# A change to a kernel

A Trainium2 kernel in raw Bass. Each change is traced through the code before it is run; then its result is given, and at the end why.

## The inputs

From the reference program:

~~~python
kernel_name = 'mk_conv_attn_hybrid_d2_conv_nchw96_2a633c'
~~~

The reference program's inputs, by name, type and shape:

~~~text
x: float32 [32, 96, 56, 56]
L0_conv_w1: float32 [576, 96, 1, 1]
L0_conv_g1: float32 [576]
L0_conv_b1: float32 [576]
L0_conv_w2: float32 [576, 1, 3, 3]
L0_conv_g2: float32 [576]
L0_conv_b2: float32 [576]
L0_conv_w3: float32 [96, 576, 1, 1]
L0_conv_g3: float32 [96]
L0_conv_b3: float32 [96]
L1_attn_w1: float32 [192, 96]
L1_attn_bn1_gamma: float32 [192]
L1_attn_bn1_beta: float32 [192]
L1_attn_bn1_mean: float32 [192]
L1_attn_bn1_var: float32 [192]
L1_attn_r: float32 [192, 192]
L1_attn_i: float32 [192, 192]
L1_attn_rb: float32 [192]
L1_attn_ib: float32 [192]
L1_attn_w2: float32 [96, 192]
L1_attn_bn2_gamma: float32 [96]
L1_attn_bn2_beta: float32 [96]
L1_attn_bn2_mean: float32 [96]
L1_attn_bn2_var: float32 [96]
L1_ffn_W1: float32 [384, 96]
L1_ffn_b1: float32 [384]
L1_ffn_W2: float32 [96, 384]
L1_ffn_b2: float32 [96]
~~~

## The kernel

This version passes the check below. Parts that the changes do not touch are left out, as marked.

~~~python
from contextlib import ExitStack
import numpy as np
import concourse.bass as bass
from concourse import mybir
ALU = mybir.AluOpType
ACT = mybir.ActivationFunctionType
AX = mybir.AxisListType
F32 = mybir.dt.float32
F16 = mybir.dt.float16
F8 = mybir.dt.float8e5
C = 96
PL = 576
GRP = 5
W = 56
TOK = W * W
PW = W + 2
ROWS = 8
CH = ROWS * W
NCH = TOK // CH
H = 192
HID = 384
MT = HID // 128
KH = W // 2 + 1
KP = 32
NJ = W // 2
TP = 2 * W
EPS = 1e-5
UN = PL // 64
SL = W // 2 + 1
QS = 7
QN = QS * W
# ... lines 32 to 37 stand in the diff
        return
    eng.wait_ge(sem, value)
def tables():
    n1, p2 = np.divmod(np.arange(TP), 2)
    k1 = np.arange(KH)
    t1 = np.zeros((TP, NJ, 2, 2, KP))
    t4 = np.zeros((2, 2, KP, NJ, W, 2))
    half = np.where((k1 == 0) | (k1 == KH - 1), 0.5, 1.0)[:, None]
    for j in range(NJ):
        for b in range(2):
            n = 56 * n1 + 2 * j + b
            th = 2 * np.pi * ((n[:, None] * k1[None]) % TOK) / TOK
            on = (p2 == b)[:, None]
            t1[:, j, b, 0, :KH] = np.cos(th) * on
            t1[:, j, b, 1, :KH] = -np.sin(th) * on
            n = 56 * np.arange(W) + 2 * j + b
            th = 2 * np.pi * ((k1[:, None] * n[None]) % TOK) / TOK
            t4[b, 0, :KH, j, :, b] = np.cos(th) * half
            t4[b, 1, :KH, j, :, b] = -np.sin(th) * half
    k2 = np.arange(W)
    n2 = 2 * np.arange(NJ)[None, :] + np.arange(2)[:, None]
    th = 2 * np.pi * ((n2[:, :, None] * k2) % W) / W
    co, si = np.cos(th) / W, np.sin(th) / W
    g2 = np.zeros((2, 2, NJ, 2, W))
    g2[:, 0, :, 0], g2[:, 0, :, 1] = co, -si
    g2[:, 1, :, 0], g2[:, 1, :, 1] = si, co
    g3 = np.zeros((2, W, 2, 2, NJ))
    ct, st = co.transpose(2, 0, 1), si.transpose(2, 0, 1)
# ... lines 66 to 78 left out
def build(nc, x4, cw1, g1, b1, cw2, g2, b2, cw3, g3, b3, aw1, bn1g, bn1b, bn1m, bn1v, ar, ai, arb, aib,
# ... lines 80 to 85 left out
    z2_d = nc.dram_tensor("z2_scratch", (NP, 4, 128, 9, 2 * QN), F32, kind="Internal").ap()
    z3_d = nc.dram_tensor("z3_scratch", (NB, C, TOK), F32, kind="Internal").ap()
    t_d = nc.dram_tensor("t_scratch", (NB, C, TOK), F32, kind="Internal").ap()
    a_d = nc.dram_tensor("a_scratch", (NB, 128, NJ, H), F32, kind="Internal").ap()
    c_d = nc.dram_tensor("c_scratch", (NB, KP, 4, NJ, C), F32, kind="Internal").ap()
    keep = ExitStack()
    with keep:
        def sb(name, shape, dt=F32, ctx=keep):
            return ctx.enter_context(nc.sbuf_tensor(name, shape, dt))
        def sem(name, ctx=keep):
            return ctx.enter_context(nc.semaphore(name))
# ... lines 97 to 103 left out
        fq1 = sb("fq1", [C, HID], F8)
        fq2 = sb("fq2", [128, MT, C], F8)
        fqb1 = sb("fqb1", [128, MT])
        fqb2 = sb("fqb2", [C, 1])
        epsc = sb("epsc", [128, 1])
        early = keep.enter_context(ExitStack())
        ident = sb("ident", [128, 128], ctx=early)
        ones = sb("ones", [C, 128], ctx=early)
        t1e = sb("t1e", [C, 640], ctx=early)
        w3T = sb("w3T", [128, GRP, C], ctx=early)
        w2t = sb("w2t", [128, UN, 9], ctx=early)
        lane = sb("lane", [128, 34], ctx=early)
        alpha = sb("alpha", [128, 3], ctx=early)
        bnp1 = sb("bnp1", [128, 2, UN], ctx=early)
        bnp = sb("bnp", [128, 2, GRP], ctx=early)
        bnp3 = sb("bnp3", [C, 2], ctx=early)
        s1 = sb("s1", [128, 2, UN], ctx=early)
        s1m = sb("s1m", [128, 2, 2, UN], ctx=early)
        s2 = sb("s2", [128, 2, GRP], ctx=early)
        def bn_finish(dve, link, mean, var, gamma, beta, al, out_s, out_b, tmp, s_var, s_std, base):
            link(nc.vector.tensor_scalar(tmp[0], var, al, al, ALU.mult, ALU.mult))
            nc.vector.tensor_scalar(tmp[0], tmp[0], EPS, None, ALU.add).then_inc(s_var, 1)
            dve.wait_ge(s_std, base + 1)
            link(nc.vector.reciprocal(tmp[1], tmp[0]))
            link(nc.vector.tensor_tensor(tmp[1], tmp[1], gamma, ALU.mult))
            link(nc.vector.tensor_scalar(out_s, tmp[1], al, None, ALU.mult))
            link(nc.vector.tensor_tensor(tmp[1], mean, out_s, ALU.mult))
# ... lines 131 to 139 stand in the diff
        ldx = [sem(f"conv_x_loaded{m}", pre) for m in range(2)]
        xhi_ready = sem("xhi_written", pre)
        xlo_ready = sem("xlo_written", pre)
# ... lines 143 to 158 stand in the diff
            flat = [sb(f"flat{k}", [C, n], ctx=st) for k, n in enumerate((PL, 9 * PL // C, PL))]
            flat_abs = sb("flat_abs", [C, PL], ctx=st)
            flat_m = sb("flat_m", [C, PL], ctx=st)
            rows = sb("rows", [C, 3], ctx=st)
            thr = sb("thr", [128, 3, 2], ctx=st)
            low = sb("low", [128, GRP * C], ctx=st)
            w3e = sb("w3e", [C, 640], ctx=st)
            w2n = sb("w2n", [128, UN, 9], ctx=st)
            aw1n = sb("aw1n", [C, 2, C + 1], ctx=st)
            abn = sb("abn", [C, 2, 4], ctx=st)
            abn2 = sb("abn2", [C, 4], ctx=st)
            aw2n = sb("aw2n", [C, 256], ctx=st)
            w2qt = sb("w2qt", [128, C], ctx=st)
            asc = sb("asc", [C, 3, 1], ctx=st)
            fw1n = sb("fw1n", [128, MT, C], ctx=st)
            fw2n = sb("fw2n", [C, HID], ctx=st)
            fbn = sb("fbn", [128, MT + 1], ctx=st)
            fb8 = sb("fb8", [128, MT + 1], F8, ctx=st)
            ps = [st.enter_context(nc.psum_tensor(f"sps{k}", [128, 512], F32)) for k in range(4)]
            s_ld = sem("setup_loads", st)
            s_sch = sem("setup_chain", st)
            s_rows = sem("rows_ready", st)
            s_tot = sem("totals_ready", st)
            s_svar = sem("setup_var", st)
            s_sstd = sem("setup_std", st)
            s_tin = sem("transpose_inputs", st)
            s_tout = sem("transposed", st)
# ... lines 186 to 190 left out
            for t in range(4):
                loads.append((w1n[:, t, :], cw1.rearrange("p c a b -> p (c a b)")[128 * t:128 * t + 128, :]))
                for k, v in enumerate((g2, b2)):
                    loads.append((bnp[:, k, t:t + 1], col(v)[128 * t:128 * t + 128, :]))
            for h in range(2):
                rows_h = slice(64 * h, 64 * h + 64)
                loads.append((w1n[rows_h, 4, :], cw1.rearrange("p c a b -> p (c a b)")[512:576, :]))
                for k, v in enumerate((g2, b2)):
                    loads.append((bnp[rows_h, k, 4:5], col(v)[512:576, :]))
                loads.append((aw1n[:, h, 0:C], aw1[C * h:C * h + C, :]))
                for k, v in enumerate((bn1g, bn1b, bn1m, bn1v)):
                    loads.append((abn[:, h, k:k + 1], col(v)[C * h:C * h + C, :]))
            for q in range(4):
                quad = slice(32 * q, 32 * q + 32)
                loads.append((w2n[quad, :, :], cw2.rearrange("(u g c) a h w -> g c u (a h w)", g=2, c=32)[q // 2]))
                for k, v in enumerate((g1, b1)):
# ... lines 207 to 213 left out
            for k, v in enumerate((bn2g, bn2b, bn2m, bn2v)):
# ... lines 215 to 217 left out
            for k, v in enumerate((ar, ai)):
# ... lines 219 to 222 left out
            for k, v in enumerate((arb, aib)):
# ... lines 224 to 232 left out
            turns = [(w1n[:, t, :], 128, C, t1e[:, 128 * t:128 * t + 128]) for t in range(GRP)]
# ... lines 234 to 238 left out
            def totals_tensor(pe, k):
                pe.wait_ge(s_rows, k + 1)
                bank, cols = (ps[0], rows[:, 0:1]) if k % 2 == 0 else (ps[1], rows[:, 1:3])
                nc.tensor.matmul(bank[:, 0:1 + k % 2], ones[:, :], cols, start=True, stop=True).then_inc(s_tot, 1)
            def turn_tensor(pe, n):
                src, p, f, dst = turns[n]
# ... lines 245 to 248 left out
                nc.tensor.transpose(ps[2 + n % 2][0:f, 0:p], src, ident[0:p, 0:p]).then_inc(s_tout, 1)
# ... lines 250 to 255 left out
            def setup_vector(dve):
# ... lines 257 to 270 left out
                for k, n in enumerate((C * PL, 9 * PL, C * PL)):
# ... lines 272 to 274 left out
                    nc.vector.tensor_reduce(rows[:, 0:1], flat_abs[:, 0:f], AX.X, ALU.add).then_inc(s_rows, 1)
# ... lines 276 to 279 left out
                    link(nc.vector.tensor_reduce(rows[:, 1:2], flat_m[:, 0:f], AX.X, ALU.add))
                    link(nc.vector.tensor_tensor(flat_m[:, 0:f], flat_m[:, 0:f], flat_abs[:, 0:f], ALU.mult))
                    nc.vector.tensor_reduce(rows[:, 2:3], flat_m[:, 0:f], AX.X, ALU.add).then_inc(s_rows, 1)
                    dve.wait_ge(s_tot, 2 * k + 2)
                    link(nc.vector.tensor_scalar(low[:, 0:1], ps[1][:, 0:1], 1.0, None, ALU.max))
                    link(nc.vector.reciprocal(low[:, 1:2], low[:, 0:1]))
                    link(nc.vector.tensor_tensor(alpha[:, k:k + 1], ps[1][:, 1:2], low[:, 1:2], ALU.mult))
                def ternary(dst, src, p, n, k):
                    link(nc.vector.tensor_scalar(low[0:p, 0:n], src, thr[0:p, k, 1:2], None, ALU.is_lt))
                    link(nc.vector.scalar_tensor_tensor(out=dst, in0=src, scalar=thr[0:p, k, 0:1], in1=low[0:p, 0:n],
                                                        op0=ALU.is_gt, op1=ALU.subtract))
# ... lines 291 to 293 left out
                ternary(w2t[:, :, :].rearrange("p t c -> p (t c)"), w2v, 128, UN * 9, 1)
# ... lines 295 to 297 left out
                for h in range(2):
# ... lines 299 to 304 left out
                    link(nc.vector.tensor_scalar(aw1n[:, h, 0:C], aw1n[:, h, 0:C], asc[:, 2, :], None, ALU.subtract))
                    link(nc.vector.tensor_tensor(asc[:, 2, :], m, asc[:, 1, :], ALU.mult))
                    link(nc.vector.tensor_tensor(aw1n[:, h, C:C + 1], b, asc[:, 2, :], ALU.subtract))
# ... lines 308 to 312 left out
                link(nc.vector.tensor_tensor(w2shift[:, :], b, asc[:, 2, :], ALU.subtract))
# ... lines 314 to 317 left out
                nc.vector.tensor_copy(low[0:1, 0:1], fbn[0:1, 0:1]).then_inc(s_tin, 1)
                for n, (src, p, f, dst) in enumerate(turns):
# ... lines 320 to 324 left out
                for q in range(2):
                    rows_q = slice(64 * q, 64 * q + 64)
# ... lines 327 to 332 left out
            t1d = sb("t1d", [C, 2 * UN, 2, 32], ctx=st)
            prod = sb("prod", [C, PL], ctx=st)
            prodd = sb("prodd", [C, 2 * UN, 2, 32], ctx=st)
            gtmp = [sb(f"gtmp{k}", [128, UN], ctx=st) for k in range(4)]
            tps = [st.enter_context(nc.psum_tensor(f"tps{k}", [TP, 4, 128], F32)) for k in range(2)]
            gps = [st.enter_context(nc.psum_tensor(f"gps{k}", [C, 512], F32)) for k in range(2)]
            yps = ps[0:2]
            ld = [sem(f"x_loaded{m}", st) for m in range(2)]
            turned = sem("x_turned", st)
            copied = sem("xT_copied", st)
            s_gacc = sem("gram_added", st)
            xt_used = sem("xT_used", st)
            s_ch = sem("gram_chain", st)
            s_init = sem("gram_init", st)
            s_y = sem("gy_done", st)
            s_prod = sem("prod_ready", st)
            s_q = sem("sums_done", st)
            s_var = sem("bn1_var", st)
            s_std = sem("bn1_std", st)
            block = st.enter_context(nc.Block())
            NG = NJ // 4
            @block.sync
            def _(sp):
                sp.dma_start(ident[:, :], ident_d).then_inc(s_ident, 16)
                for n in range(NB):
                    if n >= 2:
                        sp.wait_ge(turned, (n - 1) * NG)
                    sp.dma_start(xa[:, n % 2, :], x[n]).then_inc(ld[n % 2], 16)
                    if n >= 1:
                        for dst, src in loads[10 * n - 10:10 * n]:
                            sp.dma_start(dst, src, allow_slow_non_contiguous=True).then_inc(s_ld, 16)
# ... lines 364 to 369 stand in the diff
                        n = i * (2 * NG) + NG * m
                        if g < NG:
                            if g == 0:
                                pe.wait_ge(ld[m], i * 16 + 16)
                            wait_count(pe, copied, n + g - 1)
                            for k in range(4):
                                at = (4 * g + k) * TP
                                ins = nc.tensor.transpose(tps[g % 2][:, k, 0:C], xa[:, m, at:at + TP], ident[0:C, 0:C])
                            ins.then_inc(turned, 1)
                        if g >= 1:
                            pe.wait_ge(copied, n + g)
                            for k in range(4):
                                b = (g - 1) % 2
                                ins = nc.tensor.matmul(gps[m][:, 0:C + 1], xT[:, b, k, 0:C], xT[:, b, k, :],
                                                       start=(i == 0 and g == 1 and k == 0),
                                                       stop=(i == NP - 1 and g == NG and k == 3))
                            ins.then_inc(xt_used, 1)
                        setup_tensor(pe, (2 * i + m) * (NG + 1) + g)
            @block.tensor
            def _(pe):
                pe.wait_ge(s_ident, 16)
                for i in range(NP):
                    gram_tensor(pe, i)
                for step in range(NB * (NG + 1), 130 + len(turns)):
                    setup_tensor(pe, step)
                pe.wait_ge(s_gacc, 1)
                for k, (a, n) in enumerate(((0, 512), (512, 64))):
                    nc.tensor.matmul(yps[k][0:C, 0:n], gacc[:, 0:C], t1e[:, a:a + n], start=True, stop=True).then_inc(s_y, 1)
                pe.wait_ge(s_prod, 1)
                for u in range(UN):
# ... lines 400 to 402 left out
                    ins = nc.tensor.matmul(yps[0][:, UN + u:UN + u + 1], both, ones[:, 0:1], start=True, stop=True)
                ins.then_inc(s_q, 1)
            def gram_scalar(act, i):
                for m in range(2):
                    for g in range(NG):
# ... lines 408 to 410 left out
                        nc.scalar.activation(xT[:, g % 2, :, 0:C], tps[g % 2][:, :, 0:C], ACT.Copy).then_inc(copied, 1)
            @block.scalar
            def _(act):
                act.wait_ge(s_init, 1)
                for i in range(NP):
                    gram_scalar(act, i)
                    if i == min(5, NP - 1):
                        for k, v in enumerate((abn[:, :, 3:4], abn2[:, 3:4])):
                            act.wait_ge(s_svar, k + 1)
                            nc.scalar.activation(v, v, ACT.Sqrt).then_inc(s_sstd, 1)
                for c in range(NCH):
                    xhi_scalar(act, 0, 0, c)
                act.wait_ge(s_var, 1)
                nc.scalar.activation(gtmp[0][:, :], gtmp[0][:, :], ACT.Sqrt).then_inc(s_std, 1)
            @block.gpsimd
            def _(pool):
                for c in range(NCH):
                    xlo_pool(pool, 0, 0, c)
            @block.vector
            def _(dve):
                chain = [0]
                def link(ins):
                    chain[0] += 1
                    ins.then_inc(s_ch, 1)
                    dve.wait_ge(s_ch, chain[0])
                nc.vector.memset(xT[:, :, :, C:C + 1], 1.0).then_inc(s_init, 1)
                setup_vector(dve)
                for y in range(2):
                    link(nc.vector.tensor_copy(t1d[:, :, y, :], t1e[:, 0:PL].rearrange("p (q c) -> p q c", c=32)))
                tap_chain = [0]
                def tap_link(ins):
                    tap_chain[0] += 1
# ... lines 443 to 449 stand in the diff
                tap_link(nc.vector.tensor_scalar(wv[:, 0, 1, :, :], w[:, :, 0, :], odd, None, ALU.mult))
                tap_link(nc.vector.tensor_scalar(wv[:, 1, 0, :, :], w[:, :, 2, :], even, None, ALU.mult))
                tap_link(nc.vector.tensor_scalar(wv[:, 1, 1, :, :], w[:, :, 2, :], odd, None, ALU.mult))
                tap_link(nc.vector.scalar_tensor_tensor(out=wv[:, 0, 0, :, :], in0=w[:, :, 1, :], scalar=odd,
                                                    in1=wv[:, 0, 0, :, :], op0=ALU.mult, op1=ALU.add))
                tap_link(nc.vector.scalar_tensor_tensor(out=wv[:, 1, 1, :, :], in0=w[:, :, 1, :], scalar=even,
                                                    in1=wv[:, 1, 1, :, :], op0=ALU.mult, op1=ALU.add))
                one = lane[:, 0:32].unsqueeze(1).broadcast_to([128, UN * 3, 32])
                for da in range(2):
                    for y in range(2):
                        to = taps[:, :, da, :, y, :]
                        v = wv[:, da, y, :, :].unsqueeze(3).broadcast_to([128, UN, 3, 32])
                        nc.vector.tensor_tensor(to, one.rearrange("p (u x) c -> p u x c", u=UN), v,
                                                ALU.mult).then_inc(s_taps, 1)
                dve.wait_ge(xt_used, NB * NG)
                link(nc.vector.tensor_copy(gacc[:, :], gps[0][:, 0:C + 1]))
                nc.vector.tensor_tensor(gacc[:, :], gacc[:, :], gps[1][:, 0:C + 1], ALU.add).then_inc(s_gacc, 1)
                for k, (a, n) in enumerate(((0, 512), (512, 64))):
                    dve.wait_ge(s_y, k + 1)
                    link(nc.vector.tensor_tensor(prod[:, a:a + n], t1e[:, a:a + n], yps[k][0:C, 0:n], ALU.mult))
                v = prod[:, :].rearrange("p (q c) -> p q c", c=32)
                link(nc.vector.tensor_copy(prodd[:, :, 0, :], v))
                nc.vector.tensor_copy(prodd[:, :, 1, :], v).then_inc(s_prod, 1)
                dve.wait_ge(s_q, 1)
                mean, var = gtmp[2][:, :], gtmp[3][:, :]
                link(nc.vector.tensor_scalar(mean, yps[0][:, 0:UN], 1.0 / COUNT, None, ALU.mult))
                link(nc.vector.tensor_scalar(var, yps[0][:, UN:2 * UN], 1.0 / COUNT, None, ALU.mult))
                link(nc.vector.tensor_tensor(gtmp[0][:, :], mean, mean, ALU.mult))
                link(nc.vector.tensor_tensor(var, var, gtmp[0][:, :], ALU.subtract))
# ... lines 479 to 484 left out
        with st:
            hhi = sb("hhi", [128, 3, SL, PW], F16, ctx=st)
            hlo = sb("hlo", [128, 3, SL, PW], F16, ctx=st)
            z2 = sb("z2", [128, 3, 2, 2, QN], ctx=st)
            stats = sb("stats", [128, NP, 2 * UN, 24], ctx=st)
            mvs = sb("mvs", [128, 2, UN, 2, 2], ctx=st)
            mv = sb("mv", [128, UN, 2, 2], ctx=st)
            mvt = sb("mvt", [128, GRP, 2], ctx=st)
            gtmp = [sb(f"ctmp{k}", [128, GRP], ctx=st) for k in range(2)]
            c1 = st.enter_context(nc.psum_tensor("c1ps", [128, 4, 512], F32))
            dw = st.enter_context(nc.psum_tensor("dwps", [128, 2, 2, 512], F32))
            c1_full = sem("conv1_done", st)
            h_ready = sem("h32_written", st)
            hi_ready = sem("hi_written", st)
            lo_ready = sem("lo_written", st)
            dw_full = sem("depthwise_done", st)
            za_done = sem("z2_first_copied", st)
            zd_done = sem("z2_second_copied", st)
            s_stat = sem("z2_stats", st)
            stz = [sem(f"z2_stored{k}", st) for k in range(3)]
            s_settled = sem("conv_settled", st)
            s_ch = sem("conv_chain", st)
            s_aggr = sem("z2_stats_gathered", st)
            s_mix = sem("mix_in", st)
            s_mixed = sem("mix_done", st)
            s_var = sem("bn2_var", st)
            s_std = sem("bn2_std", st)
            block = st.enter_context(nc.Block())
            NV = 2 * UN
            NN = NP * NV
            def store_z2(sp, i, v):
                n = i * NV + v
                sp.wait_ge(za_done, n + 1)
                sp.wait_ge(zd_done, n + 1)
                m, u = v // UN, v % UN
                p, slot = (64 * m, 8) if u == UN - 1 else (64 * (u % 2), 4 * m + u // 2)
                for q in range(4):
                    dst = z2_d[i, q, p:p + 64, slot, :].rearrange("(g c) x -> c g x", g=2)
                    src = z2[32 * q:32 * q + 32, v % 3, :, :, :].rearrange("p g r x -> p g (r x)")
# ... lines 524 to 529 stand in the diff
                        sp.dma_start(xin[:, m, :], x[2 * i + 2 + m]).then_inc(ldx[m], 16)
                    if v >= 2:
                        store_z2(sp, i, v - 2)
                    elif before:
                        store_z2(sp, i - 1, NV + v - 2)
            @block.sync
            def _(sp):
                conv_sync(sp, 0, False, True)
                for i in range(1, NP - 1):
                    conv_sync(sp, i, True, True)
                conv_sync(sp, NP - 1, True, False)
                for v in (NV - 2, NV - 1):
# ... lines 542 to 567 stand in the diff
                pe.wait_ge(hi_ready, n + 1)
                pe.wait_ge(lo_ready, n + 1)
                for r in range(2):
                    wait_count(pe, (za_done, zd_done)[r], n)
                    pe.sem_inc(s_settled, 1)
                    k = 0
                    for part in (hhi, hlo):
                        for da in range(2):
                            for dx in range(3):
                                for g in range(2):
                                    half = slice(64 * g, 64 * g + 64)
                                    for j in range(2):
                                        a0 = QS * (2 * r + j) + da
                                        ins = nc.tensor.matmul(
                                            dw[64 * j:64 * j + 64, r, g, 0:QN],
                                            taps[half, u, da, dx, :, :].rearrange("p y c -> p (y c)"),
                                            part[half, s, a0:a0 + QS, dx:dx + W], start=(k == 0), stop=(k == 11))
                                k += 1
                    ins.then_inc(dw_full, 1)
            def conv_tensor(pe, i, before):
                for v in range(NV):
                    conv1_tensor(pe, i, v)
                    if v >= 2:
                        depthwise(pe, i, v - 2)
                    elif before:
                        depthwise(pe, i - 1, NV + v - 2)
# ... lines 594 to 599 stand in the diff
                for v in (NV - 2, NV - 1):
                    depthwise(pe, NP - 1, v)
                pe.wait_ge(s_mix, 1)
                for q in range(4):
                    o = c1[32 * q:32 * q + 32, 0, :]
                    n = UN // 2 + 1 - q // 2
                    nc.tensor.matmul(o[:, 0:2 * n], lane[:, 0:32], mv[:, q // 2::2, q % 2, :], start=True, stop=True)
                    if q >= 2:
                        ins = nc.tensor.matmul(o[:, 2 * n:2 * n + 2], lane[:, 0:32], mv[:, UN - 1, q % 2, :],
# ... lines 609 to 615 stand in the diff
                wait_count(act, stz[v % 3], (i * (NV // 3) + v // 3) * 64)
                wait_count(act, s_stat, (n - 2) * 4)
                nc.scalar.activation(z2[:, v % 3, :, 0, :], dw[:, 0, :, 0:QN], ACT.Copy).then_inc(za_done, 1)
            def conv_scalar(act, i, before, more):
                for v in range(NV):
# ... lines 621 to 632 stand in the diff
                                             ).then_inc(h_ready, 1)
                    split = split_of(i, v, more)
                    if split is not None:
                        xhi_scalar(act, *split)
                    if v >= 2:
                        copy_first(act, i, v - 2)
                    elif before:
                        copy_first(act, i - 1, NV + v - 2)
            @block.scalar
            def _(act):
                act.wait_ge(s_zero, 1)
                conv_scalar(act, 0, False, True)
                for i in range(1, NP - 1):
                    conv_scalar(act, i, True, True)
                conv_scalar(act, NP - 1, True, False)
                for v in (NV - 2, NV - 1):
                    copy_first(act, NP - 1, v)
                act.wait_ge(s_var, 1)
                nc.scalar.activation(gtmp[0][:, :], gtmp[0][:, :], ACT.Sqrt).then_inc(s_std, 1)
            def conv_pool(pool, i, more):
                for v in range(NV):
                    n = i * NV + v
                    split = split_of(i, v, more)
                    if split is not None:
                        xlo_pool(pool, *split)
                    pool.wait_ge(hi_ready, n + 1)
                    wait_count(pool, dw_full, (n - 2) * 2)
                    to, h, hi = (q[:, v % 3, :, :].rearrange("p a b -> p (a b)") for q in (hlo, h32, hhi))
                    nc.gpsimd.tensor_tensor(to, h, hi, ALU.subtract).then_inc(lo_ready, 1)
            @block.gpsimd
# ... lines 663 to 667 left out
            def take_stats(dve, i, v, r):
                dve.wait_ge((za_done, zd_done)[r], i * NV + v + 1)
                for g in range(2):
                    at = 12 * g + 6 * r
                    nc.vector.bn_stats(stats[:, i, v, at:at + 6], z2[:, v % 3, g, r, :]).then_inc(s_stat, 1)
            def copy_second(dve, i, v):
                dve.wait_ge(dw_full, (i * NV + v) * 2 + 2)
                wait_count(dve, stz[v % 3], (i * (NV // 3) + v // 3) * 64)
                nc.vector.tensor_copy(z2[:, v % 3, :, 1, :], dw[:, 1, :, 0:QN]).then_inc(zd_done, 1)
            LAST = 3
            EARLY = NP - LAST
            gathered = [(u, g) for u in range(UN) for g in range(2)]
            def gather_early(dve, u, g):
                dve.wait_ge(s_stat, EARLY * NV * 4)
                nc.vector.bn_aggr(mvs[:, 0, u, g, :], stats[:, 0:EARLY, u:u + UN + 1:UN, 12 * g:12 * g + 12]
                                  ).then_inc(s_aggr, 1)
            def gather_late(dve, u, g):
                dve.wait_ge(s_stat, (NN - UN + u + 1) * 4)
                nc.vector.bn_aggr(mvs[:, 1, u, g, :], stats[:, EARLY:NP, u:u + UN + 1:UN, 12 * g:12 * g + 12]
                                  ).then_inc(s_aggr, 1)
            def gather(dve, i, v):
# ... lines 689 to 692 left out
                u = v - UN - 3
# ... lines 694 to 696 left out
            def conv_vector(dve, i, before):
                for v in range(NV):
                    n = i * NV + v
                    late = (i, v - 2) if v >= 2 else (i - 1, NV + v - 2) if before else None
                    if late is not None:
                        take_stats(dve, *late, 0)
                    dve.wait_ge(h_ready, n * 3 + 3)
                    wait_count(dve, dw_full, (n - 2) * 2)
                    to, h = (q[:, v % 3, :, :].rearrange("p a b -> p (a b)") for q in (hhi, h32))
                    nc.vector.tensor_copy(to, h).then_inc(hi_ready, 1)
                    if late is not None:
# ... lines 708 to 711 left out
            def _(dve):
# ... lines 713 to 724 left out
                for u in range(NV - UN - 3, UN):
                    for g in range(2):
                        gather_late(dve, u, g)
                dve.wait_ge(s_aggr, 4 * UN)
                sq = wv[:, :, :, :, :].rearrange("p a b u x -> p (a b u x)")[:, 0:4 * UN]
# ... lines 730 to 736 left out
                link(nc.vector.tensor_scalar(mvt[:, :, :].rearrange("p t k -> p (t k)"), c1[:, 0, 0:2 * GRP], 0.25 * LAST / NP,
                                             None, ALU.mult))
                link(nc.vector.tensor_tensor(gtmp[0][:, :], mvt[:, :, 0], mvt[:, :, 0], ALU.mult))
                link(nc.vector.tensor_tensor(gtmp[0][:, :], mvt[:, :, 1], gtmp[0][:, :], ALU.subtract))
# ... lines 741 to 743 left out
        pre.close()
        st = ExitStack()
        with st:
            QC = TOK // 4
            z2m = sb("z2m", [128, 4, 9, QC], ctx=st)
            hl = sb("h2_split", [128, 2, 2, 2, 2, QC], F16, ctx=st)
            w3h = sb("w3h", [128, 2, C], F16, ctx=st)
# ... lines 751 to 768 left out
            def load_quarter(sp, i, q):
                for m, slots in enumerate((slice(0, 4), slice(4, 9))):
                    sp.dma_start(z2m[:, q, slots, :], z2_d[i, q, :, slots, :]).then_inc(ldm[q][m], 16)
            def store_half(sp, i, h):
                sp.wait_ge(z3_ready, (i * 2 + h + 1) * 8)
                for m in range(2):
                    to = z3_d[2 * i + m].rearrange("c (a h x) -> h c a x", a=2, h=2)[h]
                    sp.dma_start(to, z3[:, h, m, :, :]).then_inc(stz[h], 16)
# ... lines 777 to 794 left out
            def project_scalar(act, i):
                for q in range(4):
                    for m in range(2):
                        act.wait_ge(ldm[q][m], i * 16 + 16)
                        for t in (2, 3, 0, 1):
                            v = z2m[:, q, 4 * m + t, :]
                            nc.scalar.activation(v, v, ACT.Relu, bias=s2[:, 1, t:t + 1], scale=s2[:, 0, t:t + 1]
                                                 ).then_inc(h2_ready, 1)
                    v = z2m[:, q, 8, :]
                    nc.scalar.activation(v, v, ACT.Relu, bias=s2[:, 1, 4:5], scale=s2[:, 0, 4:5]).then_inc(h2_ready, 1)
# ... lines 805 to 810 left out
            def split_views(n, m):
                h32 = z2m[:, n % 4, 4 * m + 2:4 * m + 4, :].rearrange("p t x -> p (t x)")
                hi, lo = (hl[:, n % 2, k, m, :, :].rearrange("p t x -> p (t x)") for k in range(2))
                return h32, hi, lo
            @block.gpsimd
            def _(pool):
                for n in range(4 * NP):
                    for m in range(2):
                        pool.wait_ge(hi_ready, 2 * n + m + 1)
                        wait_count(pool, p_full, 4 * n - 4)
                        h32, hi, lo = split_views(n, m)
                        nc.gpsimd.tensor_tensor(lo, h32, hi, ALU.subtract).then_inc(lo_ready, 1)
            def project_tensor(pe, i):
                for c in range(NQ):
                    n, first = i * 4 + c // 2, c % 2 == 0
                    cols = slice(c % 2 * QN, c % 2 * QN + QN)
                    banks = [pps[(2 * c + m) % 8][:, 0:QN] for m in range(2)]
                    for m in range(2):
# ... lines 829 to 831 left out
                        for t in range(2):
                            nc.tensor.matmul(banks[m], w3T[:, t, :], z2m[:, c // 2, 4 * m + t, cols],
# ... lines 834 to 836 left out
                    for m in range(2):
                        half = slice(64 * m, 64 * m + 64)
                        nc.tensor.matmul(banks[m], w3T[half, 4, :], z2m[half, c // 2, 8, cols], start=False, stop=False)
                    for m in range(2):
# ... lines 841 to 843 left out
                        for t in range(2):
                            for k in range(2):
                                ins = nc.tensor.matmul(banks[m], w3h[:, t, :], hl[:, n % 2, k, m, t, cols],
# ... lines 847 to 853 left out
            def split_vector(dve, n, m):
                dve.wait_ge(h2_ready, n * 9 + 4 * m + 2)
                wait_count(dve, p_full, 4 * n - 4)
                h32, hi, lo = split_views(n, m)
                nc.vector.tensor_copy(hi, h32).then_inc(hi_ready, 1)
            def project_vector(dve, i):
                for c in range(NQ):
# ... lines 861 to 863 left out
                    for m in range(2):
# ... lines 865 to 869 left out
                        to = z3[:, h, m, c % 2, :].rearrange("p (a b) -> p a b", b=W)[:, o:o + 2 * QS - 1:2, :]
                        nc.vector.tensor_copy(to, bank[:, 0:QN].rearrange("p (a b) -> p a b", b=W)
                                              ).then_inc(z3_ready, 1)
                        nc.vector.bn_stats(stats[:, i, m, c * 6:c * 6 + 6], bank[:, 0:QN]).then_inc(s_stat, 1)
# ... lines 874 to 896 left out
PLACES = {'load_in': (0, 143, 286, 429, 571, 714, 863),
# ... lines 898 to 952 left out
def tokens_stage(nc, st, NB, x, out, z3_d, t_d, a_d, c_d, t1_d, t4_d, g2_d, g3_d, mean_w, s3, w1a, w2p, w2q, w2shift,
                 diag, fq1, fq2, fqb1, fqb2, epsc):
    def sb(name, shape, dt=F32):
        return st.enter_context(nc.sbuf_tensor(name, shape, dt))
    def sem(name):
        return st.enter_context(nc.semaphore(name))
# ... lines 959 to 964 left out
    xin = sb("x_tok", [C, 3, CH])
    y = sb("y", [C + 1, 2, NJ, W, 2])
# ... lines 967 to 973 left out
    sp_t = sb("s_plus", [128, 2, 2, 8, W])
    dm_t = sb("d_minus", [128, 2, 2, 8, W])
    im_t = sb("imag_scaled", [128, 2, 8, W])
# ... lines 977 to 987 left out
    h16 = sb("h16", [128, 2, MT, CH], F16)
    hq = sb("hq", [128, 2, MT, CH], F8)
    o16 = sb("o16", [C, 4, CH], F16)
    onat = sb("onat", [C, W, W])
    WB, SB, X, CB, OB, L0, L1 = [
        st.enter_context(nc.psum_tensor(f"bank_{k}", [128, n, 512], F32))
# ... lines 994 to 1000 left out
        sem(k) for k in ("ln1_squared", "ln1_sums", "ln1_mean2", "ln1_var", "ln1_var_max", "ln1_std", "ln1_row"))
    w1_full, rt_done, h_done, s1_full, a_done = (
        sem(k) for k in ("w1_done", "rstd_tokens", "h_done", "stage1_done", "a_copied"))
# ... lines 1004 to 1006 left out
        sem(k) for k in ("spectrum", "spectrum_scaled", "sum_real", "diff_real", "sum_imag", "diff_imag", "relu_plus",
                         "z_done"))
# ... lines 1009 to 1013 left out
        sem(k) for k in ("ln2_squared", "ln2_sums", "ln2_mean", "ln2_mean2", "ln2_var", "ln2_var_max", "ln2_std",
                         "ln2_rstd"))
    bm_full, xc_done, br_full, yq_done = (sem(k) for k in ("mean_spread", "centred", "rstd_spread", "normed"))
    f1_full, h16_done, hb_done, hq_done, f2_full, o_done, ob_done, out_done, st_out = (
        sem(k) for k in ("mlp1_done", "mlp1_copied", "mlp1_biased", "mlp1_quantised", "mlp2_done", "mlp2_copied",
                         "mlp2_biased", "out_done", "out_stored"))
# ... lines 1020 to 1023 left out
    at = PLACES
    def here(s, name, live):
        return [(at[name].index(s + NT * lag), lag) for lag in range(len(live))
                if live[lag] and s + NT * lag in at[name]]
# ... lines 1028 to 1042 left out
    def load_in(sp, n, c):
        wait_count(sp, y_done, n * NCH + max(c - 2, 0))
        cols = slice(c * CH, c * CH + CH)
        sp.dma_start(zin[:, c % 3, :], z3_d[n, :, cols]).then_inc(ld_in[c % 3], 16)
        sp.dma_start(xin[:, c % 3, :], x[n, :, cols]).then_inc(ld_in[c % 3], 16)
    def load_row(sp, f, par, r):
# ... lines 1049 to 1051 left out
        for q, c in enumerate(cs):
            row = y[C:C + 1, par, 4 * c:4 * c + 4, :, :].rearrange("p j a b -> p (j a b)")
            sp.dma_start(row, va[32 * q:32 * q + 1, :]).then_inc(ld_row, 16)
    def load_b(sp, f, k):
# ... lines 1056 to 1061 left out
        src = a_d[f, 4 * k0:4 * (k0 + n)].rearrange("(k q) j c -> (q j) k c", q=4)
        sp.dma_start(bt[:, k0:k0 + n, :], src).then_inc(ld_b[k], 16)
    def store_c(sp, m, k):
        sp.wait_ge(c_done, m * 8 + 2 * k + 2)
        to = c_d[m, 8 * k:8 * k + 8].rearrange("k q j c -> (q j) k c")
        sp.dma_start(to, cc[:, k % 2, :, :]).then_inc(st_c[k % 2], 16)
    def load_d(sp, m, k):
# ... lines 1069 to 1071 left out
        src = c_d[m, 8 * k:8 * k + 8].rearrange("k q j c -> (k q) j c")
        sp.dma_start(d[32 * k:32 * k + 32, :, :], src).then_inc(ld_d, 16)
    def load_t(sp, b, c):
# ... lines 1075 to 1077 left out
        cols = slice(c * CH, c * CH + CH)
        sp.dma_start(tb[:, cols], t_d[b, :, cols]).then_inc(ld_t if c < NCH - 1 else ld_t6, 16)
# ... lines 1080 to 1118 left out
    def mean1_tensor(pe, f, par, r):
# ... lines 1120 to 1123 left out
        for q, c in enumerate(chunks_of(r)):
            rows = y[0:C, par, 4 * c:4 * c + 4, :, :].rearrange("p j a b -> p (j a b)")
            nc.tensor.matmul(L0[32 * q:32 * q + 32, 0, 0:CH], mean_w[:, 0:32], rows, start=True, stop=True)
    def square1_tensor(pe, f, r):
        pe.wait_ge(sq1_done, f * 2 + r + 1)
        for q, c in enumerate(chunks_of(r)):
            ins = nc.tensor.matmul(L1[32 * q:32 * q + 32, 0, 0:CH], mean_w[:, 0:32], sq[:, q, :], start=True, stop=True)
        ins.then_inc(sum1_full, 1)
    def mean2_tensor(pe, b, r):
# ... lines 1133 to 1140 left out
        for q, c in enumerate(chunks_of(r)):
            nc.tensor.matmul(L0[32 * q:32 * q + 32, 0, 0:CH], mean_w[:, 0:32], tb[:, c * CH:c * CH + CH],
                             start=True, stop=True)
    def square2_tensor(pe, b, r):
        pe.wait_ge(sq2_done, b * 2 + r + 1)
        for q, c in enumerate(chunks_of(r)):
            ins = nc.tensor.matmul(L1[32 * q:32 * q + 32, 0, 0:CH], mean_w[:, 0:32], sq[:, q, :], start=True, stop=True)
        ins.then_inc(sum2_full, 1)
    def spread_tensor(pe, b, p, rows, full):
        for c in pair_of(p):
            r, q = c // 4, c % 4
            ins = nc.tensor.matmul(LL[c % 2][0:C, 0, 0:CH], row1[32 * q:32 * q + 1, :], rows[32 * q:32 * q + 1, r, :],
# ... lines 1153 to 1195 left out
    def w2_tensor(pe, m, u):
        pe.wait_ge(z_done, m * 12 + 2 * (2, 2, 3, 3, 5, 5, 6, 6)[u])
        wait_count(pe, c_done, m * 8 + u)
        for j, k1 in enumerate(ks_of(u)):
# ... lines 1200 to 1279 left out
    def scaled_scalar(act, m, g):
        wide, k0, n = XG[g]
        re = xs[:, 0:n, 0:W]
# ... lines 1283 to 1288 left out
        nc.scalar.activation(im_t[:, g % 2, 0:n, :], xs[:, 0:n, W:TP], ACT.Copy,
                             scale=diag[:, wide, 0:1]).then_inc(ace_done, 1)
    def relu_scalar(act, m, g):
# ... lines 1292 to 1295 left out
        nc.scalar.activation(v, v, ACT.Relu).then_inc(r_done, 1)
    def h16_scalar(act, b, k):
# ... lines 1298 to 1301 left out
        nc.scalar.activation(h16[:, c % 2, q, :], LL[k % 2][:, 0, 0:CH], ACT.Copy).then_inc(h16_done, 1)
    def o16_scalar(act, b, c):
        act.wait_ge(f2_full, b * NCH + c + 1)
        wait_count(act, out_done, b * NCH + c - min(c, 3))
        nc.scalar.activation(o16[:, c % 4, :], OB[0:C, 0, 0:CH], ACT.Copy).then_inc(o_done, 1)
# ... lines 1307 to 1314 left out
    def squares1_scalar(act, f, par, r):
# ... lines 1316 to 1320 left out
        rows = y[0:C, par, 4 * cs[0]:4 * cs[-1] + 4, :, :].rearrange("p j a b -> p (j a b)")
        to = sq[:, 0:len(cs), :].rearrange("p q c -> p (q c)")
        nc.scalar.activation(to, rows, ACT.Square).then_inc(sq1_done, 1)
    def squares2_scalar(act, b, r):
# ... lines 1325 to 1332 left out
        to = sq[:, 0:len(cs), :].rearrange("p q c -> p (q c)")
        nc.scalar.activation(to, tb[:, cs[0] * CH:(cs[-1] + 1) * CH], ACT.Square).then_inc(sq2_done, 1)
# ... lines 1335 to 1339 left out
    def mean2_scalar(act, b, r):
# ... lines 1341 to 1343 left out
        nc.scalar.activation(mrow[0:w, r, :], L0[0:w, 0, 0:CH], ACT.Copy).then_inc(mr_done, 1)
        wait_count(act, var2_done, b * 2 + r)
        nc.scalar.activation(m2b[0:w, :], L0[0:w, 0, 0:CH], ACT.Square).then_inc(m2_done, 1)
    def a_scalar(act, f, par, g):
# ... lines 1348 to 1355 left out
        nc.scalar.activation(a[:, (par + p) % 2, k:k + 2, :],
                             SB[:, 0, 0:2 * H].rearrange("p (b c) -> p b c", b=2), ACT.Copy).then_inc(a_done, 1)
    def h_scalar(act, f, g):
        act.wait_ge(rt_done, f * NG + g + 1)
        wait_count(act, s1_full, f * NG + g - 1)
        for e in range(2):
            nc.scalar.activation(h[:, g % 2, e * H:e * H + H], WB[0:TP, 0, e * (H + 1):e * (H + 1) + H], ACT.Relu,
                                 scale=rt[:, g % 2, e, :]).then_inc(h_done, 1)
    def bn3_scalar(act, n, c):
        k, per = c % 3, 3 if c % 3 == 0 else 2
# ... lines 1366 to 1399 left out
    def prep_pool(pool, n, par, c):
# ... lines 1401 to 1404 left out
        to = y[0:C, par, :, ROWS * c:ROWS * c + ROWS, :].rearrange("p j a b -> p a j b")
        v, xv = (q[:, c % 3, :].rearrange("p (a j b) -> p a j b", a=ROWS, b=2) for q in (zin, xin))
        nc.gpsimd.tensor_tensor(to, v, xv, ALU.add).then_inc(y_done, 1)
    def imag_pool(pool, m, g):
# ... lines 1409 to 1413 left out
        nc.gpsimd.tensor_tensor(v, v, im, ALU.subtract).then_inc(sd_done, 1)
    def out_pool(pool, b, c):
# ... lines 1416 to 1418 left out
        to = onat[:, :, 8 * c:8 * c + 8].rearrange("p a (j b) -> p j a b", b=2)
        v, o = (q.rearrange("p (j a b) -> p j a b", j=4, b=2) for q in (tb[:, c * CH:c * CH + CH], o16[:, c % 4, :]))
        nc.gpsimd.tensor_tensor(to, v, o, ALU.add).then_inc(out_done, 1)
# ... lines 1422 to 1432 left out
    def real_vector(dve, m, g):
# ... lines 1434 to 1436 left out
        im = xs[:, 0:n, W:TP]
# ... lines 1438 to 1442 left out
    def fold_vector(dve, m, g):
# ... lines 1444 to 1448 left out
        to = zq if wide else zp[:, k0 // 8 % 2, :, :]
        for k, op in ((0, ALU.add), (1, ALU.subtract)):
            nc.vector.scalar_tensor_tensor(out=to[:, 0:n, W * k:W * k + W], in0=dm_t[:, g % 2, k, 0:n, :], scalar=0.0,
                                           in1=sp_t[:, g % 2, k, 0:n, :], op0=ALU.max, op1=op).then_inc(z_done, 1)
    def var_vector(dve, v, m2, w, var_done, max_done, count):
        nc.vector.tensor_tensor(v, L1[0:w, 0, 0:CH], m2[0:w, :], ALU.subtract).then_inc(var_done, 1)
# ... lines 1455 to 1477 left out
    def centre_vector(dve, b, c):
        dve.wait_ge(bm_full, b * NCH + c + 1)
        wait_count(dve, yq_done, b * NCH + c - 1)
        nc.vector.tensor_tensor(xc[:, c % 2, :], tb[:, c * CH:c * CH + CH], LL[c % 2][0:C, 0, 0:CH],
                                ALU.subtract).then_inc(xc_done, 1)
# ... lines 1483 to 1582 left out
~~~

## The check

Each version is built for the chip and then run in the instruction-level simulator with its race detector on. The run must end, and the outputs must be finite and agree with the reference within bounds. A version can fail by a data race, a semaphore race, a deadlock, NaN or inf, wrong values, a read of memory that it has not written, or a refusal by the build. The simulator fills memory that was never written with NaN and refuses most reads of bytes that still belong to an earlier tile. The race detector takes semaphore waits and drains, with what follows from them, as order. Queue order serves between TensorE's matmuls and transposes, except in the row-tile case below; on another engine it does not order a compute instruction's write after an earlier compute instruction's read, whatever the distance. It also counts as data races, when nothing orders them, two engines on one PSUM bank and 32-partition quadrant, reads included; two matmuls from different row tiles of one tiling mode into one bank and quadrant; and two Pool instructions in which different Q7 cores both read or both write the same 16 partitions, the cores being counted from each operand's start partition. A wait on an engine's compute instruction covers its earlier compute instructions. Most reads of SBUF or PSUM bytes last written under another tensor's name are refused, padding included.

## Change 1, to the kernel above

~~~diff
--- before.py
+++ after.py
@@ -32,6 +32,7 @@
 NQ = TOK // QN
 CS = 9
 CN = CS * W
+LS = 5
 NP4 = NJ // 4
 def wait_count(eng, sem, value):
     if isinstance(value, int) and value <= 0:
@@ -131,9 +132,11 @@
             link(nc.vector.tensor_tensor(out_b, beta, tmp[1], ALU.subtract))
         pre = keep.enter_context(ExitStack())
         xin = sb("xin", [C, 2, TOK], ctx=pre)
-        xhi = sb("xhi", [C, 2, W, W], F16, ctx=pre)
+        xa16 = sb("x_packed", [128, 2, W, W], F16, ctx=pre)
+        xl16 = sb("x_low_rest", [128, 2, W, W], F16, ctx=pre)
         xlo = sb("xlo", [C, 2, W, W], F16, ctx=pre)
-        t1h = sb("t1h", [C, PL], F16, ctx=pre)
+        t1h = sb("t1h", [128, PL], F16, ctx=pre)
+        t1l = sb("t1l", [128, PL], F16, ctx=pre)
         h32 = sb("h32", [128, 3, SL, PW], ctx=pre)
         wv = sb("wv", [128, 2, 2, UN, 3], ctx=pre)
         taps = sb("taps", [128, UN, 2, 3, 2, 32], F16, ctx=pre)
@@ -143,16 +146,23 @@
         s_zero = sem("borders_zero", pre)
         s_taps = sem("taps_ready", pre)
         s_wv = sem("tap_chain", pre)
+        s_t1 = sem("t1_copied", pre)
+        lo_placed = [sem(f"x_low_placed{m}", pre) for m in range(2)]
         def xhi_scalar(act, j, m, c):
             if c == 0:
                 act.wait_ge(ldx[m], j * 16 + 16)
-            to = xhi[:, m, ROWS * c:ROWS * c + ROWS, :].rearrange("p a b -> p (a b)")
+            to = xa16[0:C, m, ROWS * c:ROWS * c + ROWS, :].rearrange("p a b -> p (a b)")
             nc.scalar.activation(to, xin[:, m, c * CH:c * CH + CH], ACT.Copy).then_inc(xhi_ready, 1)
         def xlo_pool(pool, j, m, c):
             pool.wait_ge(xhi_ready, (2 * j + m) * NCH + c + 1)
             rows = slice(ROWS * c, ROWS * c + ROWS)
-            to, hi = (q[:, m, rows, :].rearrange("p a b -> p (a b)") for q in (xlo, xhi))
+            to, hi = (q[0:C, m, rows, :].rearrange("p a b -> p (a b)") for q in (xlo, xa16))
             nc.gpsimd.tensor_tensor(to, xin[:, m, c * CH:c * CH + CH], hi, ALU.subtract).then_inc(xlo_ready, 1)
+        def place_low(sp, j, m):
+            sp.wait_ge(xlo_ready, (2 * j + m + 1) * NCH)
+            sp.dma_start(xa16[C:128, m, :, :], xlo[0:128 - C, m, :, :]).then_inc(lo_placed[m], 16)
+            sp.dma_start(xl16[0:64, m, 0:W // 2 + 1, :], xlo[32:C, m, 0:W // 2 + 1, :]).then_inc(lo_placed[m], 16)
+            sp.dma_start(xl16[64:128, m, :, :], xlo[32:C, m, :, :]).then_inc(lo_placed[m], 16)
         st = ExitStack()
         with st:
             w1n = sb("w1n", [128, GRP, C], ctx=st)
@@ -364,6 +374,11 @@
                 for m in range(2):
                     sp.dma_start(xin[:, m, :], x[m]).then_inc(ldx[m], 16)
                 sp.wait_ge(s_ld, ALL)
+                sp.wait_ge(s_taps, 1)
+                sp.dma_start(t1h[C:128, :], t1h[0:128 - C, :]).then_inc(s_t1, 16)
+                for half in (slice(0, 64), slice(64, 128)):
+                    sp.dma_start(t1l[half, :], t1h[32:C, :]).then_inc(s_t1, 16)
+                place_low(sp, 0, 0)
             def gram_tensor(pe, i):
                 for m in range(2):
                     for g in range(NG + 1):
@@ -443,7 +458,7 @@
                     ins.then_inc(s_wv, 1)
                     dve.wait_ge(s_wv, tap_chain[0])
                 nc.vector.memset(h32[:, :, :, :], 0.0).then_inc(s_zero, 1)
-                nc.vector.tensor_copy(t1h[:, :], t1e[:, 0:PL]).then_inc(s_taps, 1)
+                nc.vector.tensor_copy(t1h[0:C, :], t1e[:, 0:PL]).then_inc(s_taps, 1)
                 w = w2t[:, :, :].rearrange("p u (y x) -> p u y x", y=3)
                 even, odd = lane[:, 32:33], lane[:, 33:34]
                 tap_link(nc.vector.tensor_scalar(wv[:, 0, 0, :, :], w[:, :, 0, :], even, None, ALU.mult))
@@ -524,6 +539,10 @@
                     sp.dma_start(dst, src).then_inc(stz[v % 3], 16)
             def conv_sync(sp, i, before, more):
                 for v in range(NV):
+                    if v == 7:
+                        place_low(sp, i, 1)
+                    if more and v == 16:
+                        place_low(sp, i + 1, 0)
                     if more and v in (1, 8):
                         m = v // 8
                         sp.wait_ge(xlo_ready, (2 * i + m + 1) * NCH)
@@ -542,26 +561,33 @@
                     store_z2(sp, NP - 1, v)
                 for k in range(3):
                     sp.wait_ge(stz[k], 64 * NN // 3)
+            HI_TOP, HI_END, LOW = 0, 1, 2
+            WALK = ((0, HI_TOP, 3, 0, 2), (1, HI_END, 1, 0, CS), (0, HI_TOP, 0, 0, CS), (1, HI_END, 2, 0, CS),
+                    (0, HI_TOP, 1, 0, CS), (1, HI_END, 0, 0, CS), (0, HI_TOP, 2, 0, CS), (1, LOW, 1, LS, CS),
+                    (0, LOW, 0, 0, CS), (1, LOW, 2, 0, CS), (0, LOW, 1, 0, LS), (1, HI_END, 3, 0, 2),
+                    (1, LOW, 3, 0, 2))
+            OPENS = {3: 0, 1: 1, 0: 2, 2: 3}
             def conv1_tensor(pe, i, v):
                 n = i * NV + v
                 m, u = v // UN, v % UN
                 if u == 0:
-                    pe.wait_ge(xlo_ready, (2 * i + m + 1) * NCH)
+                    pe.wait_ge(lo_placed[m], (i + 1) * 48)
                 wait_count(pe, h_ready, n * 3)
-                for k in range(4):
-                    for part in (xhi, xlo):
-                        for q in range(4):
-                            g, y = q // 2, q % 2
-                            if k < 3:
-                                r0 = 1 + 2 * CS * k + y
-                                rows = slice(r0, r0 + 2 * CS - 1, 2)
-                            else:
-                                rows = slice(1 - y, W - y, W - 2)
-                            cols = CN if k < 3 else 2 * W
-                            ins = nc.tensor.matmul(c1[32 * q:32 * q + 32, k, 0:cols],
-                                                   t1h[:, 64 * u + 32 * g:64 * u + 32 * g + 32], part[:, m, rows, :],
-                                                   start=(part is xhi), stop=(part is xlo))
-                    ins.then_inc(c1_full, 1)
+                for at, (side, part, k, a, b) in enumerate(WALK):
+                    half = slice(64 * side, 64 * side + 64)
+                    x16, w16 = (xl16, t1l) if part == LOW else (xa16, t1h)
+                    for q in range(4):
+                        g, y = q // 2, q % 2
+                        if k < 3:
+                            r0 = 1 + 2 * CS * k + y + 2 * a
+                            rows = slice(r0, r0 + 2 * (b - a) - 1, 2)
+                        else:
+                            rows = slice(1 - y, W - y, W - 2)
+                        ins = nc.tensor.matmul(c1[32 * q:32 * q + 32, k, a * W:b * W],
+                                               w16[half, 64 * u + 32 * g:64 * u + 32 * g + 32], x16[half, m, rows, :],
+                                               start=(OPENS[k] == at), stop=(part == LOW))
+                    if (k, a, part) in ((1, 0, LOW), (3, 0, LOW)):
+                        ins.then_inc(c1_full, 1)
             def depthwise(pe, i, v):
                 n = i * NV + v
                 s, u = v % 3, v % UN
@@ -594,6 +620,7 @@
             @block.tensor
             def _(pe):
                 pe.wait_ge(s_taps, 5)
+                pe.wait_ge(s_t1, 48)
                 conv_tensor(pe, 0, False)
                 for i in range(1, NP):
                     conv_tensor(pe, i, True)
@@ -609,7 +636,7 @@
                                                start=True, stop=True)
                 ins.then_inc(s_mixed, 1)
             def split_of(i, v, more):
-                return (i, 1, v - 1) if 1 <= v <= NCH else (i + 1, 0, v - 10) if more and 10 <= v < 10 + NCH else None
+                return (i, 1, v) if v < NCH else (i + 1, 0, v - UN) if more and UN <= v < UN + NCH else None
             def copy_first(act, i, v):
                 n = i * NV + v
                 act.wait_ge(dw_full, 2 * n + 1)
@@ -621,12 +648,12 @@
                     s, u = v % 3, v % UN
                     n = i * NV + v
                     wait_count(act, lo_ready, n - 2)
-                    act.wait_ge(c1_full, n * 4 + 3)
+                    act.wait_ge(c1_full, n * 2 + 1)
                     src = c1[:, 0:3, 0:CN].rearrange("p k (a b) -> p k a b", b=W)
                     to = h32[:, s, 1:1 + 3 * CS, 1:1 + W].rearrange("p (k a) b -> p k a b", k=3)
                     nc.scalar.activation(to, src, ACT.Relu, bias=s1[:, 1, u:u + 1], scale=s1[:, 0, u:u + 1]
                                          ).then_inc(h_ready, 1)
-                    act.wait_ge(c1_full, n * 4 + 4)
+                    act.wait_ge(c1_full, n * 2 + 2)
                     for e in range(2):
                         nc.scalar.activation(h32[:, s, (SL - 1) * e, 1:1 + W], c1[:, 3, W * e:W * e + W], ACT.Relu,
                                              bias=s1m[:, e, 1, u:u + 1], scale=s1m[:, e, 0, u:u + 1]
~~~

### Trace

1. The hunks in order.
- `LS = 5`: new split point.
- `xhi` becomes `xa16` [128,2,56,56] F16; new `xl16`, `t1l`; `t1h` grows to 128 partitions.
- New semaphores `s_t1`, `lo_placed[0..1]`. `xhi_scalar` writes `xa16[0:C]`, `xlo_pool` reads it. `place_low` issues three SBUF-to-SBUF DMAs.
- Setup SP: three weight DMAs on `s_t1`, then `place_low(sp, 0, 0)`.
- VectorE copy writes only `t1h[0:C]`.
- `conv_sync`: `place_low` at v = 7 and v = 16.
- `conv1_tensor`: K=64 matmuls in two row tiles by `WALK`, PSUM `c1` banks 0..3, two `c1_full` increments per n.
- TensorE waits `s_t1 >= 48`.
- `split_of` moves one step earlier.
- ScalarE waits `n*2+1`, `n*2+2`.

2. Space. `xl16` adds 2·56·56·2 = 12544 bytes, `t1l` 1152, together 13696 per partition. Widening to 128 partitions costs nothing per partition. The lines with `xa`, `xT`, `gacc` are left out, so the total cannot be formed.

3. Coverage of the sum. Side 0 of `xa16` is hi channels 0..63. Side 1 is hi 64..95 plus lo 0..31, with `t1h[C:128] = t1h[0:32]`. LOW is lo 32..95 with `t1l = t1h[32:C]` on either half. Each bank needs HI_TOP, HI_END and LOW once per column.
- Bank 3: steps 0, 11, 12.
- Bank 1: steps 1, 4, LOW as 7 (5..9) and 10 (0..5).
- Bank 0: steps 2, 5, 8.
- Bank 2: steps 3, 6, 9.
`OPENS` names the first step of each bank, all full width; each q has its own quadrant. The sums are complete.

4. Are the rows read written? Side-0 LOW reads: step 8, k=0, rows up to 1+1+16 = 18; step 10, k=1, r0 = 19+y, count 5, last row 20+8 = 28. `xl16[0:64, m, 0:29]` holds rows 0..28. Step 7 starts at 29+y on side 1, which holds all 56 rows. `place_low(0,0)` and `place_low(0,1)` precede the first reads through `lo_placed[m] >= 48`. No unwritten read.

5. Counts. `lo_placed[m]` gains 48 per pair i; the wait is `(i+1)*48`. For i=0, m=0 the setup block supplies it; for i=NP-1, `more` at i=NP-2, v=16 supplies it. The next trio is issued after `xlo_ready` for pair i+1, checked in step 7. `c1_full` increments where `(k,a,part)` is (1,0,LOW), step 10, and (3,0,LOW), step 12: two per n. After step 10 banks 0, 1, 2 are finished (steps 8, 9, 10); steps 11 and 12 write only bank 3 while ScalarE reads banks 0..2. The Trainium skill, "PSUM — Partial Sum Buffer", states matmuls complete in program order, so the increments cover the earlier steps. `wait_count(pe, h_ready, n * 3)` still guards the refill.

6. Weight DMAs. `s_taps >= 1` is the `t1h[0:C]` copy, the first increment on `s_taps`. The DMA writes `t1h[96:128]` while the others read `t1h[32:96]`: disjoint. TensorE waits for all 48.

7. Is the earlier split a write after an unfinished read? For m=1, ScalarE at (i, v=0) writes `xa16[0:C, 1, rows 0..7]` after `c1_full >= n*2+2` with n = 18i, which covers conv1 of (i-1, 17), the last reader of m=1. For m=0, at v=9, n = 18i+9 covers (i, 8), the last reader of m=0. GpSimd overwriting `xlo[m]` follows `xhi_ready`, then `c1_full`, then TensorE's earlier `lo_placed[m]` wait, so the old DMA reads are done. The `place_low` writes follow `xlo_ready` down the same chain. These close.

8. Is there a cycle? SP at v=7 needs `xlo_ready >= (2i+2)*7`, chunk 6 from ScalarE at v=6. ScalarE up to v=6 waits on `stz` only for `copy_first` up to v-2 = 3, needing the store of slot v=0, issued by SP at v=2. `ldx[1]` for pair i was issued at v=8 of pair i-1. At v=16 SP needs chunk 6 of (i+1, 0), from ScalarE at v=15; its load went out at v=1. GpSimd at v runs `xlo_pool` before `hi_ready >= n+1`; both follow ScalarE at the same v. No cycle.

9. Row tiles in one bank. Before the change every conv1 matmul used partitions 0..95 and one row position. Now `w16[half, ...]` and `x16[half, ...]` start at partition 0 or 64 with K=64, output 32 partitions: row tile 0 and row tile 64 of one tiling mode. Does anything separate two row tiles writing one bank and quadrant? For n=0, q=0:
- step 1, side 1, writes `c1[0:32, 1, 0:504]`; step 4, side 0, accumulates there.
- step 2, side 0, bank 0; step 5, side 1, bank 0.
- step 3, side 1, bank 2; step 6, side 0, bank 2.
The loop `for at, (side, part, k, a, b) in enumerate(WALK)` contains no wait and no drain; the only TensorE waits stand before step 0.

10. Could the walk itself close this? Sides alternate and each change of side on a bank is three steps apart: bank 1 at 1→4→7→10, bank 0 at 2→5→8, bank 2 at 3→6→9. Between steps 1 and 4 lies step 2 on side 0 and step 3 on side 1. Step 3 is queue-ordered after step 1, step 4 after step 2, but no edge runs from a side-1 matmul to a side-0 one. The check grants queue order between TensorE instructions except across row tiles, and counts two matmuls from different row tiles of one mode into one bank and quadrant as a race. The Trainium skill, "PSUM — Partial Sum Buffer", leaves that synchronisation to software. Whether occupancy of an array row by an intervening matmul counts as order, the Trainium skill does not say. On the printed lines steps 1 and 4 are unordered.

11. The neighbours. `depthwise` gives each row half its own bank, `dw[..., r, g, ...]` with `half` from g, so its halves never share a bank within or across calls. Across n in conv1, `h_ready >= n*3` follows `c1_full`, which orders the halves. Inside one n there is no such line. One counter-case exists in the passing code: `project_tensor` writes `banks[m]` from `w3T[half, 4, :]` beside K=128 matmuls, which is a different tiling mode and outside the rule; it gives no cover for step 9.

12. Weighing. Values, written rows, counts and cycles close in steps 3 to 8. Space cannot be summed; a refusal would come first but nothing printed shows it. The row-tile conflict is present on every schedule, first at n=0 when step 4 writes bank 1, quadrant 0, after step 1 from the other row tile. The three-step spacing leaves a real chance that the detector derives order from intervening matmuls, but the stated rule names only waits and drains. The run is expected to stop on a data race in `c1` bank 1.

Verdict before the run: it fails with a data race (chance of passing: 36 in 100).

### Result

The version failed with a data race.

~~~text
PsumBankConflict: PSUM bank conflict (core 0): PE WRITE(c1ps) and the earlier PE WRITE(c1ps) both use PSUM bank 1, partitions 0-31, and nothing orders them: the earlier instruction is PE instruction #1843 and engine PE is only synchronized with PE instructions through #1838. PSUM collision: two Tensor Engine matmuls from different row tiles (stationary operands at SBUF partitions 64 and 0, tiling mode 64x32) write the same PSUM bank quadrant (partitions 0-31 and 0-31) without ordering. The PE array runs different row tiles of one tiling mode concurrently; on trn2 this is NRT error 1004 (PSUM_COLLISION) at 4 or more fp32 columns per matmul and silently wrong sums at 1-2 columns.
Prior Instruction I-5461 :  PE Matmult out=[dt.float32@c1ps_set+512:[[2048, 32], [1, 504]]] in=[dt.float16@x_packed_set+402472:[[6272, 64], [112, 9], [1, 56]], dt.float16@t1h_set+36864:[[576, 64], [1, 32]]] start_tensor_calc=True stop_tensor_calc=False tile_size=(64, 32) tile_position=(64, 0) 
Current Instruction I-5473 :  PE Matmult out=[dt.float32@c1ps_set+512:[[2048, 32], [1, 504]]] in=[dt.float16@x_packed_set+1064:[[6272, 64], [112, 9], [1, 56]], dt.float16@t1h_set:[[576, 64], [1, 32]]] start_tensor_calc=False stop_tensor_calc=False tile_size=(64, 32) tile_position=(0, 0) 
~~~

## Trying a fix

Step 9 found it. Prior I-5461 (#1843, tile position (64, 0), `start_tensor_calc=True`) is walk step 1, q=0; current I-5473, position (0, 0), is step 4. Both write `c1` bank 1, partitions 0-31; PE is synchronized only through #1838. Each later same-bank side change needs a completion wait.

~~~diff
--- before.py
+++ after.py
@@ -510,4 +510,5 @@
             dw = st.enter_context(nc.psum_tensor("dwps", [128, 2, 2, 512], F32))
             c1_full = sem("conv1_done", st)
+            walked = sem("conv1_walked", st)
             h_ready = sem("h32_written", st)
             hi_ready = sem("hi_written", st)
@@ -575,4 +576,6 @@
                 wait_count(pe, h_ready, n * 3)
                 for at, (side, part, k, a, b) in enumerate(WALK):
+                    if 4 <= at <= 10:
+                        pe.wait_ge(walked, n * 7 + at - 3)
                     half = slice(64 * side, 64 * side + 64)
                     x16, w16 = (xl16, t1l) if part == LOW else (xa16, t1h)
@@ -587,4 +590,6 @@
                                                w16[half, 64 * u + 32 * g:64 * u + 32 * g + 32], x16[half, m, rows, :],
                                                start=(OPENS[k] == at), stop=(part == LOW))
+                    if 1 <= at <= 7:
+                        ins.then_inc(walked, 1)
                     if (k, a, part) in ((1, 0, LOW), (3, 0, LOW)):
                         ins.then_inc(c1_full, 1)
~~~

Steps 1 to 7 each add one to `walked`; steps 4 to 10 wait for step `at - 3`, the previous writer of their bank. The wait of step 10 covers step 0 before step 11, and `h_ready` orders successive n. Seven increments per n match `n * 7`, and every wait looks back, so none can deadlock. Increments alternate between row tiles, which the race detector might question; a fault hidden behind the first stop is the other risk. Both look small. Chance of passing: 85 in 100.

The patched version stopped with an error in the simulator.

~~~text
RuntimeError: I-5504: start=False matmul into c1ps outside an open accumulation group in that PSUM bank (none started, already stopped, or the data belongs to another group): missing start=True?
~~~

### A second try, on top of the first

The first fault is gone: the run passes the steps 1 and 4 of the first message and stops on another fault that it hid. The message names I-5504, a `start=False` matmul into `c1ps` with no open group. From I-5461 (step 1, q=0), 36 matmuls and, if each takes one number, the seven new waits of steps 4 to 10 lead to I-5504: step 10, q=0. In `WALK`, bank 1 gets LOW twice, as step 7 on rows 5 to 9 and step 10 on rows 0 to 5. The change's `stop=(part == LOW)` closes the group at step 7, so step 10 finds it stopped although its columns are disjoint. The stop belongs to the last matmul of each bank and quadrant: steps 8, 9, 10 and 12, the LOW steps with `a == 0`.

~~~diff
--- before.py
+++ after.py
@@ -589,5 +589,5 @@
                         ins = nc.tensor.matmul(c1[32 * q:32 * q + 32, k, a * W:b * W],
                                                w16[half, 64 * u + 32 * g:64 * u + 32 * g + 32], x16[half, m, rows, :],
-                                               start=(OPENS[k] == at), stop=(part == LOW))
+                                               start=(OPENS[k] == at), stop=(part == LOW and a == 0))
                     if 1 <= at <= 7:
                         ins.then_inc(walked, 1)
~~~

Only step 7 has `a == LS`, so only its stop goes; banks 0, 2, 3 still close at steps 8, 9, 12, and bank 1 now closes at step 10, before ScalarE reads it. No count or size changes. Step 10 stops a group while naming only columns 0 to 280; if stops were followed by column, the read of the rest could be refused, but the message speaks of the bank. Faults in the later `place_low` traffic remain possible and weigh little. Chance of passing: 86 in 100.

The patched version passed the check.

The pass confirms that the seven waits on `walked` answer the race and that closing bank 1 at step 10 answers the refused start; the stop edit was tested only on top of the waits, and the patched version was not run on a chip. The waits cure the race; the stop edit only satisfies the simulator's rule on accumulation groups. What is given up is the overlap of a step from 4 to 10 with the step three before it. `depthwise` keeps one row tile per bank and needs no such wait.

## Why change 1 failed

The rule that decides the race is in the message and in the Trainium skill, "PSUM — Partial Sum Buffer": row tiles of one tiling mode run concurrently, and software must order their writes into one bank and quadrant. Before the change every conv1 matmul read partitions 0 to 95 and so sat at one row position, where queue order served.

The second rule is the simulator's, as the message puts it for matmuls issued as these are: once a matmul with `stop=True` has closed the group of a bank and quadrant, a `start=False` matmul into that bank and quadrant is refused until a new group is started there, even on other columns. The old loop ran over `k` outermost, so each bank's low part came last and over its full width.

The race is a hazard of the chip as well: that skill page reports error 1004 from 4 fp32 columns when such writes collide, and these writes have 504. Whether writes twelve matmuls apart overlap on a chip was not run. The early stop is another matter: the same page says that `last_mm` has no observable effect on hardware.

The trace in hindsight. The forecast was right, by the right cause: steps 9 and 12 named the pair that the message reports. Step 10 is false on two side points: steps 11 and 12 are both side 1, so the sides do not alternate to the end, and bank 3 changes side eleven steps apart (0→11), not three. Neither touches the reported pair. The result settles the doubt of step 10: intervening matmuls on the other row tile give the detector no order, so the 36 kept for a pass was too high. It also settles step 2, which rested on left-out lines: the build accepted the space.

Step 3 counted the parts of each bank correctly but did not follow `stop`. Bank 1 gets LOW twice, so its group closed at step 7 and step 10 was refused; the closing of values in step 12 missed this. Steps 7 and 8 lie mostly past the first stop; the pass of the patched version, which leaves those lines as they were, bears them out.

To carry over. When a change splits matmuls over different row positions of the array, as here at partitions 0 and 64, list for each PSUM bank and quadrant which row tiles of one tiling mode write it. Two tiles on one bank and quadrant need a semaphore wait or drain between them; spacing in the TensorE queue is not order. In the same list mark `start` on the first matmul and `stop` on the last: a part split over two steps must not close the group at its first half.
